# PSUM bank layout of the destination pass: key transposes, match products, places and scores

A Trainium2 kernel in raw Bass, reviewed for correctness before it was run.

## The reference

~~~python
import numpy as np
import jax
import jax.numpy as jnp
def _softmax(x, axis=-1):
    return jax.nn.softmax(x, axis=axis)
def _gelu(x):
    return jax.nn.gelu(x, approximate=True)
def _silu(x):
    return jax.nn.silu(x)
def _sigmoid(x):
    return jax.nn.sigmoid(x)
def _layernorm(x, axis=-1, eps=1e-05):
    m = jnp.mean(x, axis=axis, keepdims=True)
    v = jnp.var(x, axis=axis, keepdims=True)
    return (x - m) / jnp.sqrt(v + eps)
def _scatter_add(tgt, idx, src, axis=0):
    return tgt.at[idx].add(src)
def _segment_sum(src, seg, n):
    return jax.ops.segment_sum(src, seg, n)
kernel_name = 'mk_gnn_preln_d2_gnn_r8_c65a3f'
def setup_inputs(seed: int=0):
    np.random.seed(seed)
    _w = jnp.asarray
    def _rec_inputs():
        import jax
        import jax.numpy as jnp
        _gk = jax.random.key(seed)
        x = -0.000202 + 1 * jax.random.normal(jax.random.fold_in(_gk, 1), (12500, 128), jnp.float32)
        _s = jax.random.randint(jax.random.fold_in(_gk, 2), (100000,), 0, 12500, jnp.int32)
        _d = jax.random.randint(jax.random.fold_in(_gk, 3), (100000,), 0, 12500, jnp.int32)
        _loop = jnp.arange(12500, dtype=jnp.int32)
        src = jnp.concatenate([_s, _d, _loop])
        dst = jnp.concatenate([_d, _s, _loop])
        _o = jnp.argsort(dst, stable=True)
        src = src[_o]
        dst = dst[_o]
        edge_attr_128 = -5.16925e-05 + 1.00005 * jax.random.normal(jax.random.fold_in(_gk, 11), (212500, 128), jnp.float32)
        return (x, src, dst, edge_attr_128)
    x, src, dst, edge_attr_128 = _rec_inputs()
    def _L0_gnn_setup():
        import jax, jax.numpy as jnp
        import numpy as np
        N_NODES = 6250
        N_EDGES = 200000
        IN_F = 128
        HEADS = 4
        HEAD_DIM = 32
        NEG_SLOPE = 0.2
        key = jax.random.key(seed)
        k1, k2, k3, k4 = jax.random.split(key, 4)
        x = jax.random.normal(k1, (N_NODES, IN_F), dtype=jnp.float32)
        edge_index = jax.random.randint(k2, (2, N_EDGES), 0, N_NODES, dtype=jnp.int64)
        W = jax.random.normal(k3, (HEADS * HEAD_DIM, IN_F), dtype=jnp.float32) * (1.0 / np.sqrt(IN_F))
        a = jax.random.normal(k4, (HEADS, 2 * HEAD_DIM), dtype=jnp.float32) * (1.0 / np.sqrt(2 * HEAD_DIM))
        return {'x': x, 'edge_index': edge_index, 'W': W, 'a': a}
    _L0_gnn_all = _L0_gnn_setup()
    _L0_gnn_in = {k: v for k, v in _L0_gnn_all.items() if k in ('W', 'a')}
    del _L0_gnn_all
    def _L1_gnn_setup():
        import jax, jax.numpy as jnp
        import numpy as np
        N_NODES = 6250
        N_EDGES = 100000
        HIDDEN = 128
        key = jax.random.key(seed)
        ks = jax.random.split(key, 6)
        h = jax.random.normal(ks[0], (N_NODES, HIDDEN), dtype=jnp.float32)
        edge_indices = jax.random.randint(ks[1], (2, N_EDGES), 0, N_NODES, dtype=jnp.int64)
        edge_attr = jax.random.normal(ks[2], (N_EDGES, HIDDEN), dtype=jnp.float32)
        scale = 1.0 / np.sqrt(3 * HIDDEN)
        W_weight = jax.random.normal(ks[3], (3 * HIDDEN, HIDDEN), dtype=jnp.float32) * scale
        b_weight = jnp.zeros((HIDDEN,), dtype=jnp.float32)
        W_gate = jax.random.normal(ks[4], (3 * HIDDEN, HIDDEN), dtype=jnp.float32) * scale
        b_gate = jnp.zeros((HIDDEN,), dtype=jnp.float32)
        return {'h': h, 'edge_indices': edge_indices, 'edge_attr': edge_attr, 'W_weight': W_weight, 'b_weight': b_weight, 'W_gate': W_gate, 'b_gate': b_gate}
    _L1_gnn_all = _L1_gnn_setup()
    _L1_gnn_in = {k: v for k, v in _L1_gnn_all.items() if k in ('W_weight', 'b_weight', 'W_gate', 'b_gate')}
    del _L1_gnn_all
    return {'x': x, 'src': src, 'dst': dst, 'edge_attr_128': edge_attr_128, 'L0_gnn_W': _L0_gnn_in['W'], 'L0_gnn_a': _L0_gnn_in['a'], 'L1_gnn_W_weight': _L1_gnn_in['W_weight'], 'L1_gnn_b_weight': _L1_gnn_in['b_weight'], 'L1_gnn_W_gate': _L1_gnn_in['W_gate'], 'L1_gnn_b_gate': _L1_gnn_in['b_gate']}
def reference(x, src, dst, edge_attr_128, L0_gnn_W, L0_gnn_a, L1_gnn_W_weight, L1_gnn_b_weight, L1_gnn_W_gate, L1_gnn_b_gate):
    import jax
    import jax.numpy as jnp
    def _L0_gnn_ref(x, edge_index, W, a):
        import jax, jax.numpy as jnp
        import numpy as np
        N_NODES = 6250
        N_EDGES = 200000
        IN_F = 128
        HEADS = 4
        HEAD_DIM = 32
        NEG_SLOPE = 0.2
        N = x.shape[0]
        h = (x @ W.T).reshape(N, HEADS, HEAD_DIM)
        src, dst = (edge_index[0], edge_index[1])
        a_src = a[:, :HEAD_DIM]
        a_dst = a[:, HEAD_DIM:]
        h_src = h[src]
        h_dst = h[dst]
        att = jnp.einsum('ehd,hd->eh', h_src, a_src) + jnp.einsum('ehd,hd->eh', h_dst, a_dst)
        att = jax.nn.leaky_relu(att, negative_slope=NEG_SLOPE)
        msgs = att[..., None] * h_src
        out = jax.ops.segment_sum(msgs, dst, num_segments=N)
        return out.reshape(N, HEADS * HEAD_DIM)
    def _L1_gnn_ref(h, edge_indices, edge_attr, W_weight, b_weight, W_gate, b_gate):
        import jax, jax.numpy as jnp
        import numpy as np
        N_NODES = 6250
        N_EDGES = 100000
        HIDDEN = 128
        row = edge_indices[0]
        col = edge_indices[1]
        edge_input = jnp.concatenate([h[row], h[col], edge_attr], axis=-1)
        messages = jax.nn.relu(edge_input @ W_weight + b_weight)
        gates = jax.nn.sigmoid(edge_input @ W_gate + b_gate)
        messages = messages * gates
        h_new = jax.ops.segment_sum(messages, row, num_segments=h.shape[0])
        return h_new
    edge_index = jnp.stack([src, dst])
    h = jnp.maximum(_layernorm(x, axis=-1), 0.0)
    x = x + _L0_gnn_ref(h, edge_index, L0_gnn_W, L0_gnn_a)
    h = jnp.maximum(_layernorm(x, axis=-1), 0.0)
    x = x + _L1_gnn_ref(h, edge_index, edge_attr_128, L1_gnn_W_weight, L1_gnn_b_weight, L1_gnn_W_gate, L1_gnn_b_gate)
    return x
_drawn_inputs = setup_inputs
def setup_inputs(seed=0):
    import zlib
    import numpy as np
    out = dict(_drawn_inputs(seed))
    spreads = {'L1_gnn_b_weight': (0.0, 0.1), 'L1_gnn_b_gate': (0.0, 0.1)}
    factors = {}
    for name, (base, spread) in spreads.items():
        noise = np.random.default_rng([zlib.crc32(name.encode()), seed]).standard_normal(out[name].shape)
        drawn = base * np.exp(spread * noise) if base else spread * noise
        out[name] = jnp.asarray(drawn.astype(out[name].dtype))
    for name, factor in factors.items():
        out[name] = (out[name] * factor).astype(out[name].dtype)
    return out
~~~

## The kernel before

This version failed with a data race:

~~~text
PsumBankConflict: PSUM bank conflict (core 0): Activation READ(ps) and the earlier PE WRITE(ps) both use PSUM bank 2, partitions 0-31, and nothing orders them: the earlier instruction is PE instruction #774 and engine Activation is only synchronized with PE instructions through #762. Two engines may not access one 2048-byte PSUM bank within the same 32-partition quadrant at the same time, reads included and whether or not their bytes overlap (here partitions 0-127 on PE and 0-127 on Activation): the bank is one single-ported RAM per partition and the hardware does not arbitrate. On trn2 the NEFF runs to completion and NRT reports TRAINIUM_NC_ERROR_TYPE_PSUM_COLLISION (NRT_EXEC_COMPLETED_WITH_ERR, code 1004), a colliding read can return corrupted data and a colliding Activation or DVE write is mostly dropped; measured for every pairing of a PE write, an Activation read or write and a DVE read or write in one block, clean across quadrants and across banks. Order the two with a semaphore wait, or put them on different banks. (neuron-cc's scheduler fences such pairs, in a pass concourse does not run; Tile serializes the accesses to each PSUM bank.)
Prior Instruction I-2229 :  PE Matmult out=[dt.float32@ps_set+1408:[[4096, 128], [1, 128]]] in=[dt.bfloat16@ident_b_set:[[128, 128], [1, 128]], dt.bfloat16@hot_set+1408:[[4096, 128], [1, 128]]] start_tensor_calc=True stop_tensor_calc=True tile_size=(128, 128) tile_position=(0, 0)  update:S[turned_ps]++1
[cut]
~~~

Parts that the change does not touch are left out, as marked.

~~~python
from contextlib import ExitStack
import concourse.bass as bass
from concourse import mybir
P = 128
F = 128
HEADS, HD = 4, 32
J = 8
GE = J * P
U = 4
C = 4
PN = 125
NT = C * PN
TW = F + HEADS
YW = 2 * F + 8
XU = 4
B = 32
NODES_IN_BUCKET = 16
EPS = 1e-5
SLOPE = 0.2
FAR = -8.0
H = P // 2
LOW = 512
MIDDLE = 209 * LOW
ALU = mybir.AluOpType
ACT = mybir.ActivationFunctionType
AX = mybir.AxisListType
# ... lines 27 to 29 left out
def gnn_kernel(nc, x, src, dst, edge_attr, W, a, W_weight, b_weight, W_gate, b_gate, out):
    N, E = x.shape[0], src.shape[0]
    G = -(-E // (GE * U)) * U
    PAD = N + P
    PAD_SRC = -(-N // P) * P
    FULL, REST = E // GE, E % GE
    CH = [(k, min(P, G - k)) for k in range(0, G, P)]
    PADDED = [k for k, (g0, n) in enumerate(CH) if g0 + n > FULL]
    T = N // NT
    WINDOWS = -(-N // P)
    GU = G // U
    GC = G + U
    TAIL = (G + 1) * GE - E
    KH = 2 * G + 2
    ZERO = -(-N // GU // 2) * 2
# ... lines 45 to 47 left out
    with ExitStack() as ctx:
        def sb(name, shape, dt=F32):
            return ctx.enter_context(nc.sbuf_tensor(name, shape, dt))
        def sem(name):
            return ctx.enter_context(nc.semaphore(name))
        def sems(name, n):
            return [sem(f"{name}{i}") for i in range(n)]
        def dram(name, shape, dt=F32):
            return nc.dram_tensor(name, shape, dt, kind="Internal").ap()
        table0 = dram("table0", [N + P, TW])
        score_dst = dram("score_dst", [N + P, 3 * HEADS], BF16)
        x1 = dram("x1", [N + P, F])
        late = dram("late", [N + P, F])
# ... lines 61 to 70 left out
        ident = sb("ident", [P, P])
        ident_b = sb("ident_b", [P, P], BF16)
        before_b = sb("before_b", [P, 4, P], BF16)
        before_3 = sb("before_3", [B, 4, B])
        ones = sb("ones", [P, P])
# ... lines 76 to 79 left out
        eps = sb("eps", [P, 1])
        less_three = sb("less_three", [P, 1])
        tail = sb("tail", [P, 4, YW])
        w0 = sb("w0", [P, F])
        a_diag = sb("a_diag", [P, 2 * HEADS])
        w0t = sb("w0t", [P, TW + HEADS])
        w_nodes = sb("w_nodes", [P, 4 * F])
        w_edge = sb("w_edge", [P, 2 * F])
        bias_row = sb("bias_row", [1, 2 * F])
        bias = sb("bias", [P, 2 * F])
        srcf = sb("srcf", [P, GC, J])
        dstf = sb("dstf", [P, GC, J])
# ... lines 92 to 114 left out
        hot = sb("hot", [P, U, 4 * B * J], BF16)
        hot_t = sb("hot_t", [P, 2, J, P], BF16)
        earlier = sb("earlier", [P, J, P], BF16)
        picked = sb("picked", [P, J, B])
        xt = sb("xt", [P, XU, C, F])
        stats = sb("stats", [P, XU, C, 6])
# ... lines 121 to 125 left out
        t0 = sb("t0", [P, XU, C, TW])
        sd0 = sb("sd0", [P, XU, C, 3, HEADS], BF16)
        sd_rest = sb("sd_rest", [P, XU, C, HEADS])
        sidx = sb("sidx", [P, U, J], I32)
        sdw = sb("sdw", [P, U, 3 * HEADS], BF16)
        nodes_w = sb("nodes_w", [P, U, 2 * F])
        ea = sb("ea", [P, U, J * F])
        gat = sb("gat", [P, U, J * TW])
        rows = sb("rows", [P, U, J, YW])
        rel = sb("rel", [P, U, J])
        rel_b = sb("rel_b", [P, J], BF16)
        above = sb("above", [P, J])
        inside = sb("inside", [P, J])
        shift = sb("shift", [P, J])
        lin = sb("lin", [P, J, HEADS])
        to_edge = sb("to_edge", [P, 2, GE])
        to_node = sb("to_node", [P, 2, GE])
        msg = sb("msg", [P, 2, GE])
        x1w = sb("x1w", [P, F])
        x1o = sb("x1o", [P, F])
        ps = ctx.enter_context(nc.psum_tensor("ps", [P, 8, 512], F32))
        spread = ps[:, 0:2, :]
        iota_ps = ps[:, 5, 0:P]
        iota_m_ps = ps[:, 5, P + J * HEADS:P + J * HEADS + 2 * B]
        att = ps[:, 5, P:P + J * HEADS].rearrange("p (j h) -> p j h", j=J)
        tp = ps[:, 6, :]
        hot_r = hot[:].rearrange("p t (r b j) -> p t r b j", r=4, b=B)
        hot_j = hot[:].rearrange("p t (j r b) -> p t j r b", j=J, r=4)
        to_edge_b = to_edge[:, 0, :].bitcast(BF16)[:, 0:GE]
        ab = rows[:].rearrange("p s j f -> p s (j f)")[:, :, 0:2 * C * 2 * F].rearrange(
            "p s (h c f) -> p s h c f", h=2, c=C)
        flat_gat = gat[:].rearrange("p s f -> p (s f)")
        eat = flat_gat[:, 0:4 * 4 * P].rearrange("p (r h n) -> p r h n", r=2, h=2)
        pre = flat_gat[:, 0:2 * J * 2 * F].rearrange("p (r j f) -> p r j f", r=2, j=J)
        sig = ea[:, 0:2, :].rearrange("p r (j f) -> p r j f", j=J)
        by_src = to_node[:].rearrange("p r n -> p (r n)").rearrange("p (s u a n) -> p s u a n", s=U, u=J // 2, a=2)
        sums = [xn[:, k, 0, :] for k in range(4)]
        HALVES = ((0, 0), (0, 1), (1, 0), (1, 1))
        def prep_int(k):
            return rows[:, k].rearrange("p j f -> p (j f)")[:, 0:2 * GE].bitcast(I32).rearrange(
                "p (s e) -> p s e", s=2)
        def prep_real(k, s):
            return ea[:, 2 * k + s, :]
        diag = to_edge[:, 0, 0:4 * P].rearrange("p (c n) -> p c n", c=4)
        same = to_edge[:, 1, 0:2 * P].rearrange("p (h n) -> p h n", h=2)
# ... lines 171 to 194 left out
        spread_up, to_edge_up = sems("spread_up", 2), sems("to_edge_up", 2)
        slot_up, msgs0, expanded = sem("slot_up"), sem("msgs0"), sem("expanded")
        gathered, sdw_in = sems("gathered", U), sems("sdw_in", U)
        dve0, to_node0 = sem("dve0"), sem("to_node0")
        acc_up, copied0 = sem("acc_up"), sem("copied0")
        x1_in, x1_st = sem("x1_in"), sem("x1_st")
        hot_up, turned_ps, turned_sb = sem("hot_up"), sem("turned_ps"), sem("turned_sb")
        counts_ps = sem("counts_ps")
        run_dve, digits_up = sem("run_dve"), sem("digits_up")
        equal_ps, earlier_up, places_ps, picked_up, pos_up = (
            sem("equal_ps"), sem("earlier_up"), sem("places_ps"), sem("picked_up"), sem("pos_up"))
        ea_in, bw_in = sems("ea_in", U), sems("bw_in", U)
        ea_tp, ea_t, z1_up, part_up = sem("ea_tp"), sem("ea_t"), sem("z1_up"), sem("part_up")
# ... lines 208 to 216 left out
        N_PADS, N_CONST = 1 + 2 * len(PADDED), 30 + 2 * len(PADDED)
        N_WEIGHT = 16 * (1 + 2 * HEADS + 6 + 2)
        def node_rows(table, t):
            return table[bass.ds(t * NT, NT), :].rearrange("(p c) f -> p (c f)", c=C)
        LAST, LC = 10, N // PN // 10
# ... lines 222 to 233 left out
        def _(sp):
# ... lines 235 to 245 left out
            sp.dma_start(w0[:], W).then_inc(weights, 16)
            for h in range(HEADS):
                for i in range(2):
                    sp.dma_start(a_diag[h * HD:(h + 1) * HD, i * HEADS + h:i * HEADS + h + 1],
                                 a[h:h + 1, i * HD:(i + 1) * HD].rearrange("o d -> d o")).then_inc(weights, 16)
            for i, w in enumerate((W_weight, W_gate)):
# ... lines 252 to 273 left out
            with sp.Fori(0, passes) as w:
                sp.wait_ge(pass_go[0], w + 1)
                sp.sem_inc(past_waits, 1)
                with sp.Fori(0, GU) as i:
                    sp.dma_start(late[bass.ds(i * ZERO, ZERO), :].rearrange("(p c) f -> p (c f)", c=2),
                                 zeros[0:ZERO // 2, :]).then_inc(zeroed, 16)
                    for s in range(U):
                        sp.wait_ge(expanded, U * (w * GU + i) + s + 1)
                        sp.sem_inc(past_waits, 1)
                        first = window_start(U * i + s)
# ... lines 284 to 288 left out
            def load_edges(g, s, n):
                whole, part = n // J, n % J
                if n == GE:
                    whole, part = P // 2, J
                last = whole + (P // 2 if n == GE else 1)
                rows_of = edge_attr[bass.ds(g * GE, n), :] if n else None
                if whole:
# ... lines 296 to 299 left out
                if part:
                    sp.dma_start(ea[whole:last, s, 0:part * F], rows_of[whole * J:n, :].rearrange(
                        "(p j) f -> p (j f)", j=part)).then_inc(ea_in[s], 16)
                else:
# ... lines 304 to 351 left out
        def _(pool):
# ... lines 353 to 363 left out
            const(nc.gpsimd.memset(eps[:], EPS))
            const(nc.gpsimd.memset(less_three[:], -3.0))
            const(nc.gpsimd.iota(iota_n[:], [[1, P]], base=0, channel_multiplier=0,
                                 allow_small_or_imprecise_dtypes=True))
# ... lines 368 to 384 left out
            const(nc.gpsimd.memset(before_b[:], 0.0))
            const(nc.gpsimd.affine_select(out=before_b[:], in_=before_b[:], pattern=[[0, 4], [1, P]],
                                          compare_op=ALU.is_gt, fill=FAR, base=0, channel_multiplier=-1))
            for d in range(2):
                const(nc.gpsimd.tensor_copy(iota_b[:, d], iota_n[:, 0:B].unsqueeze(2).to_broadcast([P, B, J])))
            const(nc.gpsimd.tensor_copy(ident_b[:], ident[:]))
            const(nc.gpsimd.memset(zeros[:], 0.0))
            for at, n, mask, less in ((0, B, LOW - 1, LOW // 2), (B, B, 0x3FFFF - (LOW - 1), MIDDLE), (2 * B, 2 * B, 0, 0)):
                const(nc.gpsimd.memset(masks[at:at + n, :], mask))
                const(nc.gpsimd.memset(middle[at:at + n, :], float(less)))
            const(nc.gpsimd.memset(tail[:], 0.0))
            const(nc.gpsimd.memset(tail[:, :, 2 * F:2 * F + 1], float(PAD_SRC)))
# ... lines 397 to 399 left out
            for s in range(XU):
                at = N + P // XU * s
                for table, empty, done in ((x1, zeros[0:P // XU, 0:F], x_stored),
                                           (score_dst, zeros[:].bitcast(BF16)[0:P // XU, 0:3 * HEADS], t_stored),
                                           (table_b, zeros[0:P // XU, :], t_stored)):
                    pool.dma_start(table[at:at + P // XU, :], empty).then_inc(done[s], 16)
            pool.dma_start(table_a[N:N + P, :], zeros[:]).then_inc(tails, 16)
            pool.dma_start(table0[N:N + P, :], zeros[:, 0:TW]).then_inc(tails, 16)
            per = TAIL // 4
            whole = per // 4
            for k in range(4):
                at = E + k * per
                pool.dma_start(parts[at:at + 4 * whole, :].rearrange("(p c) f -> p c f", c=4),
                               tail[0:whole, :, :]).then_inc(placed[k], 16)
                pool.dma_start(parts[at + 4 * whole:at + per, :].rearrange("(p c) f -> p c f", p=1),
                               tail[0:1, 0:per % 4, :]).then_inc(placed[k], 16)
            def store_x(t, s):
# ... lines 417 to 515 left out
        def _(pe):
            pe.wait_ge(consts, N_CONST)
            pe.wait_ge(weights, N_WEIGHT)
            pe.transpose(ps[:, 0, 0:F], w0[:], ident[:])
            pe.matmul(ps[:, 1, 0:2 * HEADS], w0[:], a_diag[:], start=True, stop=True)
            pe.matmul(ps[:, 2, 0:2 * F], ones[0:1, :], bias_row[:], start=True, stop=True).then_inc(w_ps, 1)
            pe.wait_ge(prep_diag, 1)
# ... lines 523 to 566 left out
            def node_products(layer, t, s):
                n = t + layer * T
                pe.wait_ge(node_ht, n + 1)
                if layer == 0:
                    pe.wait_ge(node_out, t + 1)
                wt, width = (w0t, TW + HEADS) if layer == 0 else (w_nodes, 4 * F)
                for c in range(C):
                    if layer == 1 and c % 2 == 0:
# ... lines 575 to 583 left out
                node_turned(layer, 0, 0)
                with pe.Fori(0, T // XU) as i:
                    for s in range(XU):
                        node_turned(layer, XU * i + s + 1, (s + 1) % XU)
                        node_products(layer, XU * i + s, s)
                node_products(layer, T - 1, 0)
            def spread_rel(phase, f):
                pe.wait_ge(rel_b_up[phase], f)
                for j in range(J):
                    mmi = pe.matmul(spread[:, j // 4, (j % 4) * P:(j % 4 + 1) * P],
                                    rel_b[:, j:j + 1].to_broadcast([P, P]), ident_b[:], start=True, stop=True)
                mmi.then_inc(spread_up[phase], 1)
            nodes(0)
            pe.wait_ge(node_out, T + 1)
            passes = pe.value_load(passes_i[0:1, 0, 2:3], min_val=1, max_val=WINDOWS)
            def find_places(s, q):
                pe.wait_ge(earlier_up, 2 * q + 2)
                for j in range(J):
                    at = ps[:, 7, (J + j) * B:(J + j + 1) * B]
                    pe.matmul(at, hot_t[:, s % 2, j, :], digits[:, s % 2, j, :], start=True, stop=False)
                    mmi = pe.matmul(at, earlier[:, j, :], ones_b[:], start=False, stop=True)
                mmi.then_inc(places_ps, 1)
            def turn_keys(s, q):
                pe.wait_ge(hot_up, q + 1)
                for j in range(J):
                    twice = hot_j[:, s, j].rearrange("p r b -> p (r b)")
                    pe.matmul(ps[:, 2 + j // 4, (j % 4) * P:(j % 4 + 1) * P], twice, ident_b[:],
                              start=True, stop=True).then_inc(turned_ps, 1)
                    mmi = pe.matmul(ps[:, 7, j * B:J * B], twice,
                                    hot_j[:, s, j, 2, :].unsqueeze(1).to_broadcast([P, J - j, B]),
                                    start=(j == 0), stop=(j == J - 1), skip_group_check=True)
                mmi.then_inc(counts_ps, 1)
            def sum_messages(s, q):
                pe.wait_ge(to_node0, q + 1)
                pe.wait_ge(copied0, q + 2)
                pe.wait_ge(msgs0, q + 1)
                out_ps = ps[:, 4, 0:F]
                for j in range(J):
                    mmi = pe.matmul(out_ps, to_node[:, s % 2, j * P:(j + 1) * P],
                                    msg[:, s % 2, j * F:(j + 1) * F], start=(j == 0), stop=(j == J - 1))
                mmi.then_inc(acc_up, 1)
            def match_keys(s, q):
                pe.wait_ge(turned_sb, 2 * q + 2)
                for h in range(2):
                    pe.matmul(ps[:, 2 + h, :], ident_b[:], before_b[:].rearrange("p t n -> p (t n)"),
                              start=True, stop=False, skip_group_check=True)
                    for j in range(4 * h, 4 * h + 4):
                        mmi = pe.matmul(ps[:, 2 + h, (j % 4) * P:(j % 4 + 1) * P], hot_t[:, s % 2, j, :],
                                        hot_t[:, s % 2, j, :], start=False, stop=(j % 4 == 3), skip_group_check=True)
                    mmi.then_inc(equal_ps, 1)
            def by_dst_step(s, q, turn, w, first):
                if s > 0 or not first:
                    pe.wait_ge(digits_up, q)
                    turn_keys((s - 1) % U, q - 1)
                    sum_messages((s - 1) % U, q - 1)
                    if s > 1 or not first:
                        pe.wait_ge(picked_up, q)
                        find_places((s - 2) % U, q - 2)
                pe.wait_ge(to_edge_up[0], q + 1)
                pe.wait_ge(sdw_in[s], 16 * (turn + 1))
                for j in range(J):
                    for k in range(3):
                        mmi = pe.matmul(ps[:, 6, j * HEADS:(j + 1) * HEADS], to_edge_b[:, j * P:(j + 1) * P],
                                        sdw[:, s, k * HEADS:(k + 1) * HEADS], start=(k == 0), stop=(k == 2))
                mmi.then_inc(expanded, 1)
                spread_rel(0, q + w + 2)
                if s > 0 or not first:
                    match_keys((s - 1) % U, q - 1)
            with pe.Fori(0, passes) as w:
                spread_rel(0, w * G + w + 1)
                for s in range(U):
                    by_dst_step(s, w * G + s, w * GU, w, True)
                with pe.Fori(0, GU - 1) as i:
                    turn = pe.snap(w * GU + i + 1)
                    for s in range(U):
                        by_dst_step(s, U * turn + s, turn, w, False)
                q = w * G + G
                pe.wait_ge(digits_up, q)
                turn_keys(U - 1, q - 1)
                sum_messages(U - 1, q - 1)
                pe.wait_ge(picked_up, q)
# ... lines 665 to 728 left out
            def sum_rows(s, q):
                pe.wait_ge(copied2, 2 * q + 2)
                for u in range(J // 2):
                    if u % 2 == 0:
                        pe.wait_ge(m_up, 2 * q + u // 2 + 5)
                    for a in range(2):
                        at = (u // 2 * 4 + 2 * a + u % 2) * F
                        mmi = pe.matmul(ps[a * H:(a + 1) * H, 2 + a, 0:F], by_src[:, s, u, a, :],
                                        msg[:, s % 2, at:at + F], start=(u == 0), stop=(u == J // 2 - 1))
                mmi.then_inc(sum_up, 1)
            def by_src_step(s, q, turn, first):
# ... lines 740 to 755 left out
        def _(act):
# ... lines 757 to 764 left out
            def root(n, s):
                act.wait_ge(node_var, n + 1)
                nc.scalar.activation(std[0:PN, s, :], mv[0:PN, s, :, 1], ACT.Sqrt,
                                     bias=eps[0:PN, :]).then_inc(node_std, 1)
            def relu_out(layer, t, s):
                act.wait_ge(node_tp, t + layer * T + 1)
                nc.scalar.activation(ht[:, s % 2], tp[:, 0:NT], ACT.Relu).then_inc(node_ht, 1)
            def outs(layer, t, i, s):
                act.wait_ge(t_stored[s], 32 * (i + slot_rounds(s, layer) + 1))
                if layer == 0:
                    act.wait_ge(node_ps, t + 1)
                    nc.scalar.activation(t0[0:PN, s], ps[0:PN, 0:C, 0:TW], ACT.Copy)
                    nc.scalar.activation(sd0[0:PN, s, :, 0, :], ps[0:PN, 0:C, TW:TW + HEADS], ACT.Copy)
                    nc.scalar.activation(sd_rest[0:PN, s], ps[0:PN, 0:C, TW:TW + HEADS], ACT.Copy).then_inc(node_out, 1)
                    return
                for h in range(2):
                    act.wait_ge(half_up, 2 * t + h + 1)
                    nc.scalar.activation(ab[0:PN, s, 0, 2 * h], ps[0:PN, 2 * h, 0:2 * F], ACT.Copy).then_inc(a_first, 1)
                    act.wait_ge(b_first, 2 * t + h + 1)
                    nc.scalar.activation(ab[0:PN, s, 0, 2 * h + 1], ps[0:PN, 2 * h + 1, 0:2 * F],
                                         ACT.Copy).then_inc(a_second, 1)
            def nodes(layer):
                def step(t, i, s, last=False):
                    relu_out(layer, t + 1, s + 1)
                    if not last:
                        root(t + 2 + layer * T, (s + 2) % XU)
                    outs(layer, t, i, s)
# ... lines 792 to 796 left out
                        step(XU * i + s, i, s)
                for s in range(XU):
                    step(T - 1 - XU + s, T // XU - 1, s, last=s == XU - 1)
                outs(layer, T - 1, T // XU, 0)
            nodes(0)
            act.wait_ge(nodes_done, 1)
            act.wait_ge(windows_known, 2)
            passes = act.value_load(passes_i[0:1, 0, 2:3], min_val=1, max_val=WINDOWS)
            with act.Fori(0, passes) as w:
                act.wait_ge(pass_go[0], w + 1)
                act.sem_inc(past_waits, 1)
                with act.Fori(0, GU) as i:
                    turn = act.snap(w * GU + i)
                    for s in range(U):
                        q = U * turn + s
                        act.sem_inc(past_waits, 1)
                        first = act.value_load(win_i[0:1, bass.ds(U * i + s, 1)], min_val=0, max_val=N)
                        for h in range(2):
                            act.wait_ge(turned_ps, 8 * q + 4 * h + 4)
                            nc.scalar.activation(hot_t[:, s % 2, 4 * h:4 * h + 4, :].rearrange("p j e -> p (j e)"),
                                                 ps[:, 2 + h, :], ACT.Copy).then_inc(turned_sb, 1)
                        act.wait_ge(x1_st, 16 * (q + 1))
                        act.sem_inc(past_waits, 1)
                        act.dma_start(x1w[:], x1[bass.ds(first, P), :]).then_inc(x1_in, 16)
                        for h in range(2):
                            act.wait_ge(equal_ps, 2 * q + h + 1)
                            nc.scalar.activation(earlier[:, 4 * h:4 * h + 4, :].rearrange("p j e -> p (j e)"),
                                                 ps[:, 2 + h, :], ACT.Relu, bias=less_three[:]).then_inc(earlier_up, 1)
                        act.wait_ge(copied0, q + 3)
                        act.dma_start(x1[bass.ds(first, P), :], x1o[:]).then_inc(x1_st, 16)
                act.wait_ge(x1_st, 16 * (w * G + G + 1))
                act.sem_inc(pass_done[0], 1)
            nodes(1)
            def evict_turned(s, q):
                for h in range(2):
                    act.wait_ge(ea_tp, 2 * q + h + 1)
                    nc.scalar.activation(eat[:, s % 2, h, :], ps[:, 2 + h, :], ACT.Copy).then_inc(ea_t, 1)
            def evict_rows(s, q, turn):
                act.wait_ge(placed[s], 16 * J * turn + 32)
                for k in range(4):
                    act.wait_ge(z1_up, 4 * U + 4 * q + k + 1)
                    nc.scalar.activation(rows[:, s, 2 * k:2 * k + 2, 0:2 * F],
                                         ps[:, 4 + k, :].rearrange("p (j f) -> p j f", j=2),
                                         ACT.Copy).then_inc(part_up, 1)
            with act.Fori(0, passes) as w:
                evict_turned(0, w * G)
# ... lines 843 to 855 left out
            def evict_edges(s, q):
                act.wait_ge(to_edge_ps, q + 1)
                act.wait_ge(z2_up, 4 * q + 4)
                nc.scalar.activation(to_edge[:, s % 2, 0:512], ps[:, s % 2, :], ACT.Copy).then_inc(to_edge2, 1)
            def gate(s, q):
                for h in range(2):
# ... lines 862 to 864 left out
            def evict_sums(s, q):
                act.wait_ge(sum_up, q + 5)
                act.wait_ge(sums_added, q + 1)
                for a in range(2):
                    nc.scalar.activation(sums[s][a * H:(a + 1) * H, :], ps[a * H:(a + 1) * H, 2 + a, 0:F],
                                         ACT.Copy).then_inc(copied2, 1)
            def by_src_step(s, q, first):
                evict_edges(s, q)
# ... lines 873 to 895 left out
        def _(dve):
            dve.sem_inc(expanded, U)
            dve.sem_inc(picked_up, 2)
            dve.sem_inc(digits_up, 1)
# ... lines 900 to 930 left out
            nc.vector.tensor_copy(w0t[:, 0:F], ps[:, 0, 0:F]).then_inc(w_sb, 1)
            nc.vector.tensor_copy(w0t[:, F:TW + HEADS], ps[:, 1, 0:2 * HEADS]).then_inc(w_sb, 1)
            nc.vector.tensor_copy(bias[:], ps[:, 2, 0:2 * F]).then_inc(w_sb, 1)
            dve.wait_ge(prep_ps, 1)
            def passes_of(k, spans, bits):
# ... lines 936 to 993 left out
            link(nc.vector.tensor_copy(total[:, 1, :], total[:, 0, :]))
            at, d = 1, 1
            while d < B:
                link(nc.vector.tensor_copy(total[:, 3 - at, 0:d], total[:, at, 0:d]))
                link(nc.vector.tensor_tensor(total[:, 3 - at, d:B], total[:, at, d:B], total[:, at, 0:B - d], ALU.add))
                at, d = 3 - at, 2 * d
            link(nc.vector.tensor_copy(total[:, 3 - at, :], total[:, at, :]))
            dve.sem_inc(first_up, 1)
            dve.wait_ge(first_ps, 1)
# ... lines 1003 to 1040 left out
            def node_outs(t, i, s):
                dve.wait_ge(t_stored[s], 32 * (i + slot_rounds(s, 1) + 1))
                for h in range(2):
                    dve.wait_ge(half_up, 2 * t + h + 1)
                    nc.vector.tensor_tensor(ab[0:PN, s, 1, 2 * h + 1], ps[0:PN, 2 * h + 1, 2 * F:4 * F], bias[0:PN, :],
                                            ALU.add).then_inc(b_first, 1)
                    dve.wait_ge(a_first, 2 * t + h + 1)
                    nc.vector.tensor_tensor(ab[0:PN, s, 1, 2 * h], ps[0:PN, 2 * h, 2 * F:4 * F], bias[0:PN, :],
                                            ALU.add).then_inc(b_second, 1)
            def split_scores(t, s):
# ... lines 1051 to 1058 left out
            def nodes(layer):
                def step(i, s, last=False, first=False):
                    if not last:
                        normalise(layer, XU * i + s + 2, (i + 1) if s >= XU - 2 else i, (s + 2) % XU)
                    if layer == 0 and not first:
# ... lines 1064 to 1073 left out
                for s in range(XU):
                    step(T // XU - 1, s, last=s == XU - 1)
                if layer == 0:
                    split_scores(T - 2, (T - 2) % XU)
# ... lines 1078 to 1080 left out
            def windows(phase, w, done):
                to, to_i, at, step = (win_src, win_src_i, start_src, H) if phase == 2 else (win, win_i, start, P)
                dve.wait_ge(pass_done[phase], done)
                nc.vector.tensor_scalar(to[:], at[:], float(N), None, ALU.min).then_inc(pass_dve[phase], 1)
                dve.wait_ge(pass_dve[phase], 3 * w + 1)
                nc.vector.tensor_copy(to_i[:], to[:]).then_inc(pass_dve[phase], 1)
                nc.vector.tensor_scalar(at[:], at[:], float(step), None, ALU.add).then_inc(pass_dve[phase], 1)
                dve.wait_ge(pass_dve[phase], 3 * w + 3)
                dve.sem_inc(pass_go[phase], 1)
# ... lines 1090 to 1093 left out
                    rel_up[phase], 1)
            def by_node(to):
                return nc.vector.tensor_scalar(to, spread.rearrange("p b n -> p (b n)"), iota_p[:],
                                               None, ALU.is_equal)
            def by_edge(s, iota):
                return nc.vector.tensor_tensor(to_node[:, s % 2, :].rearrange("p (j n) -> p j n", j=J),
                                               iota.unsqueeze(1).to_broadcast([P, J, P]),
                                               rel[:, s % U, :].unsqueeze(2).to_broadcast([P, J, P]), ALU.is_equal)
            def dst_of(g):
                return dstf[:, bass.ds(g, 1), :].rearrange("p g j -> p (g j)")
            nodes(0)
            link(nc.vector.tensor_copy(start[:], base[:]))
            link(nc.vector.tensor_copy(iota_ps, iota_n[:]))
            link(nc.vector.tensor_copy(iota_m_ps, iota_m[:, 0:2].rearrange("p r n -> p (r n)")))
            def next_gather(s, g):
                nc.vector.tensor_copy(sidx[:, s, :], src_i[:, bass.ds(g, 1), :].rearrange(
                    "p g j -> p (g j)")).then_inc(slot_up, 1)
            def pick(s, q, g):
                nc.vector.tensor_tensor(picked[:], ps[:, 7, J * B:2 * J * B].rearrange("p (j b) -> p j b", j=J),
                                        hot_j[:, s, :, 2, :], ALU.mult).then_inc(picked_up, 1)
                dve.wait_ge(picked_up, q + 3)
                nc.vector.tensor_reduce(pos[:, bass.ds(g, 1), :].rearrange("p g j -> p (g j)"), picked[:], AX.X,
                                        ALU.add).then_inc(pos_up, 1)
            def split_run(s, q, w):
                dve.wait_ge(run_dve, 3 * q + w + 1)
                nc.vector.tensor_tensor(run[:, 1:J + 1, :], ps[:, 7, 0:J * B].rearrange("p (j b) -> p j b", j=J),
                                        run[:, 0:1, :].to_broadcast([P, J, B]), ALU.add).then_inc(run_dve, 1)
                dve.wait_ge(run_dve, 3 * q + w + 2)
                nc.vector.tensor_tensor(run_parts[:], run[:, 0:J, :], masks[:].unsqueeze(1).to_broadcast([P, J, B]),
                                        ALU.bitwise_and).then_inc(run_dve, 1)
                dve.wait_ge(run_dve, 3 * q + w + 3)
                nc.vector.tensor_scalar(digits[:, s % 2], run_parts[:], middle[:], None, ALU.subtract).then_inc(
                    digits_up, 1)
                nc.vector.tensor_copy(run[:, 0, :], run[:, J, :]).then_inc(run_dve, 1)
            def messages(s, q, turn):
                row = gat[:, s, :].rearrange("p (j f) -> p j f", j=J)
                dve.wait_ge(expanded, U + q + 1)
                dve.wait_ge(gathered[s], 16 * J * (turn + 1))
                nc.vector.tensor_tensor(lin[:], ps[:, 6, 0:J * HEADS].rearrange(
                    "p (j h) -> p j h", j=J), row[:, :, F:TW], ALU.add).then_inc(dve0, 1)
                dve.wait_ge(dve0, 2 * q + 1)
                nc.vector.scalar_tensor_tensor(att, lin[:], SLOPE, lin[:], ALU.mult, ALU.max).then_inc(dve0, 1)
                dve.wait_ge(dve0, 2 * q + 2)
                nc.vector.tensor_tensor(
                    msg[:, s % 2, :].rearrange("p (j h d) -> p j h d", j=J, h=HEADS),
                    row[:, :, 0:F].rearrange("p j (h d) -> p j h d", h=HEADS),
                    att.unsqueeze(3).to_broadcast([P, J, HEADS, HD]), ALU.mult).then_inc(msgs0, 1)
            def add_sums(q):
                dve.wait_ge(acc_up, q + 1)
                dve.wait_ge(x1_in, 16 * (q + 1))
                nc.vector.tensor_tensor(x1o[:], ps[:, 4, 0:F], x1w[:], ALU.add).then_inc(copied0, 1)
            def by_dst_step(s, q, g, turn, w, first):
                f = q + w
                last = s > 0 or not first
                if last:
                    messages((s - 1) % U, q - 1, turn if s > 0 else turn - 1)
                    dve.wait_ge(msgs0, q)
                    next_gather((s - 1) % U, g - 1 + U)
                dve.wait_ge(spread_up[0], f + 1)
                by_node(to_edge_b).then_inc(to_edge_up[0], 1)
                relative(0, dst_of(g + 1), g + 1, s + 1)
                if last:
                    dve.wait_ge(counts_ps, q)
                    split_run((s - 1) % U, q - 1, w)
                one_hot(s, g).then_inc(hot_up, 1)
                dve.wait_ge(rel_up[0], f + 1)
                dve.wait_ge(copied0, q + 1)
                by_edge(s, iota_ps).then_inc(to_node0, 1)
                if s > 1 or not first:
                    dve.wait_ge(places_ps, q - 1)
                    pick((s - 2) % U, q - 2, g - 2)
                if last:
                    add_sums(q - 1)
            with dve.Fori(0, passes) as w:
                windows(0, w, 2 * w + 1)
                nc.vector.tensor_copy(run[:, 0, :], run0[:]).then_inc(run_dve, 1)
                relative(0, dst_of(0), 0, 0)
                for s in range(U):
                    next_gather(s, s)
                for s in range(U):
                    by_dst_step(s, w * G + s, s, w * GU, w, True)
                with dve.Fori(0, GU - 1) as i:
                    turn = dve.snap(w * GU + i + 1)
                    for s in range(U):
                        by_dst_step(s, U * turn + s, U * i + U + s, turn, w, False)
                q = w * G + G
                messages(U - 1, q - 1, w * GU + GU - 1)
# ... lines 1181 to 1194 left out
            with dve.Fori(0, passes) as w:
# ... lines 1196 to 1199 left out
                with dve.Fori(0, GU) as i:
                    turn = dve.snap(w * GU + i)
                    for s in range(U):
                        q = U * turn + s
                        g = U * i + s
                        f = q + w
                        at = rel[:, s, :]
                        dve.wait_ge(rel_up[1], f + 1)
                        nc.vector.tensor_scalar(above[:], at, 0.0, None, ALU.is_ge).then_inc(dve1, 1)
                        dve.wait_ge(to_edge_up[1], f + 1)
                        nc.vector.tensor_tensor(shift[:], pos[:, bass.ds(g, 1), :].rearrange("p g j -> p (g j)"),
                                                dump_k[:], ALU.subtract).then_inc(dve1, 1)
                        relative(1, dst_of(g + 1), g + 1, s + 1)
                        dve.wait_ge(dve1, 4 * q + 1)
                        nc.vector.scalar_tensor_tensor(inside[:], at, float(P), above[:], ALU.is_lt,
                                                       ALU.mult).then_inc(dve1, 1)
                        dve.wait_ge(dve1, 4 * q + 3)
# ... lines 1217 to 1252 left out
            def by_src_step(s, q, g, turn, first):
                compare(s, q, g, turn)
                last = s > 0 or not first
                if last:
                    dve.wait_ge(m_up, 2 * q)
                for h in range(2):
                    if last:
                        add_rows((s - 1) % U, q - 1, 2 * h)
                        add_rows((s - 1) % U, q - 1, 2 * h + 1)
# ... lines 1262 to 1283 left out
_INS = ["x", "src", "dst", "edge_attr_128", "L0_gnn_W", "L0_gnn_a", "L1_gnn_W_weight", "L1_gnn_b_weight",
        "L1_gnn_W_gate", "L1_gnn_b_gate"]
def kernel(**inputs):
# ... lines 1287 to 1292 left out
    for name in _INS:
        v = _np.ascontiguousarray(inputs[name])
        arrays[f"in_{name}"] = v
        args.append(nc.dram_tensor(f"in_{name}", v.shape, _mybir.dt.from_np(v.dtype), kind="ExternalInput").ap())
    shape = arrays["in_x"].shape
    args.append(nc.dram_tensor("out_x", shape, _mybir.dt.float32, kind="ExternalOutput").ap())
# ... lines 1299 to 1302 left out
~~~

## The change

The destination pass runs a software pipeline over edge groups, with TensorE, ScalarE and VectorE sharing PSUM. The change gives each stage a bank layout in which one engine's reads do not meet TensorE's next writes. The eight key turns become bf16 transposes that fit in bank 2, the two match products move to banks 3 and 6, and the places and attention scores join the message sums in bank 4. An extra wait on `expanded` in the vector step holds its bank 4 reads of the places and message sums until that step's scores are written.

~~~diff
--- before.py
+++ after.py
@@ -148,8 +148,10 @@
         iota_ps = ps[:, 5, 0:P]
         iota_m_ps = ps[:, 5, P + J * HEADS:P + J * HEADS + 2 * B]
         att = ps[:, 5, P:P + J * HEADS].rearrange("p (j h) -> p j h", j=J)
         tp = ps[:, 6, :]
+        SCORES = F + J * B
+        turned_b = ps[:, 2, :].bitcast(BF16).rearrange("p (j e) -> p j e", j=J)
         hot_r = hot[:].rearrange("p t (r b j) -> p t r b j", r=4, b=B)
         hot_j = hot[:].rearrange("p t (j r b) -> p t j r b", j=J, r=4)
         to_edge_b = to_edge[:, 0, :].bitcast(BF16)[:, 0:GE]
         ab = rows[:].rearrange("p s j f -> p s (j f)")[:, :, 0:2 * C * 2 * F].rearrange(
@@ -598,18 +600,17 @@
             passes = pe.value_load(passes_i[0:1, 0, 2:3], min_val=1, max_val=WINDOWS)
             def find_places(s, q):
                 pe.wait_ge(earlier_up, 2 * q + 2)
                 for j in range(J):
-                    at = ps[:, 7, (J + j) * B:(J + j + 1) * B]
+                    at = ps[:, 4, F + j * B:F + (j + 1) * B]
                     pe.matmul(at, hot_t[:, s % 2, j, :], digits[:, s % 2, j, :], start=True, stop=False)
                     mmi = pe.matmul(at, earlier[:, j, :], ones_b[:], start=False, stop=True)
                 mmi.then_inc(places_ps, 1)
             def turn_keys(s, q):
                 pe.wait_ge(hot_up, q + 1)
                 for j in range(J):
                     twice = hot_j[:, s, j].rearrange("p r b -> p (r b)")
-                    pe.matmul(ps[:, 2 + j // 4, (j % 4) * P:(j % 4 + 1) * P], twice, ident_b[:],
-                              start=True, stop=True).then_inc(turned_ps, 1)
+                    pe.transpose(turned_b[:, j, :], twice, ident_b[:]).then_inc(turned_ps, 1)
                     mmi = pe.matmul(ps[:, 7, j * B:J * B], twice,
                                     hot_j[:, s, j, 2, :].unsqueeze(1).to_broadcast([P, J - j, B]),
                                     start=(j == 0), stop=(j == J - 1), skip_group_check=True)
                 mmi.then_inc(counts_ps, 1)
@@ -624,12 +625,12 @@
                 mmi.then_inc(acc_up, 1)
             def match_keys(s, q):
                 pe.wait_ge(turned_sb, 2 * q + 2)
                 for h in range(2):
-                    pe.matmul(ps[:, 2 + h, :], ident_b[:], before_b[:].rearrange("p t n -> p (t n)"),
+                    pe.matmul(ps[:, 3 + 3 * h, :], ident_b[:], before_b[:].rearrange("p t n -> p (t n)"),
                               start=True, stop=False, skip_group_check=True)
                     for j in range(4 * h, 4 * h + 4):
-                        mmi = pe.matmul(ps[:, 2 + h, (j % 4) * P:(j % 4 + 1) * P], hot_t[:, s % 2, j, :],
+                        mmi = pe.matmul(ps[:, 3 + 3 * h, (j % 4) * P:(j % 4 + 1) * P], hot_t[:, s % 2, j, :],
                                         hot_t[:, s % 2, j, :], start=False, stop=(j % 4 == 3), skip_group_check=True)
                     mmi.then_inc(equal_ps, 1)
             def by_dst_step(s, q, turn, w, first):
                 if s > 0 or not first:
@@ -642,9 +643,9 @@
                 pe.wait_ge(to_edge_up[0], q + 1)
                 pe.wait_ge(sdw_in[s], 16 * (turn + 1))
                 for j in range(J):
                     for k in range(3):
-                        mmi = pe.matmul(ps[:, 6, j * HEADS:(j + 1) * HEADS], to_edge_b[:, j * P:(j + 1) * P],
+                        mmi = pe.matmul(ps[:, 4, SCORES + j * HEADS:SCORES + (j + 1) * HEADS], to_edge_b[:, j * P:(j + 1) * P],
                                         sdw[:, s, k * HEADS:(k + 1) * HEADS], start=(k == 0), stop=(k == 2))
                 mmi.then_inc(expanded, 1)
                 spread_rel(0, q + w + 2)
                 if s > 0 or not first:
@@ -811,18 +812,18 @@
                         q = U * turn + s
                         act.sem_inc(past_waits, 1)
                         first = act.value_load(win_i[0:1, bass.ds(U * i + s, 1)], min_val=0, max_val=N)
                         for h in range(2):
-                            act.wait_ge(turned_ps, 8 * q + 4 * h + 4)
-                            nc.scalar.activation(hot_t[:, s % 2, 4 * h:4 * h + 4, :].rearrange("p j e -> p (j e)"),
-                                                 ps[:, 2 + h, :], ACT.Copy).then_inc(turned_sb, 1)
+                            act.wait_ge(turned_ps, 8 * q + 8)
+                            nc.scalar.activation(hot_t[:, s % 2, 4 * h:4 * h + 4, :], turned_b[:, 4 * h:4 * h + 4, :],
+                                                 ACT.Copy).then_inc(turned_sb, 1)
                         act.wait_ge(x1_st, 16 * (q + 1))
                         act.sem_inc(past_waits, 1)
                         act.dma_start(x1w[:], x1[bass.ds(first, P), :]).then_inc(x1_in, 16)
                         for h in range(2):
                             act.wait_ge(equal_ps, 2 * q + h + 1)
                             nc.scalar.activation(earlier[:, 4 * h:4 * h + 4, :].rearrange("p j e -> p (j e)"),
-                                                 ps[:, 2 + h, :], ACT.Relu, bias=less_three[:]).then_inc(earlier_up, 1)
+                                                 ps[:, 3 + 3 * h, :], ACT.Relu, bias=less_three[:]).then_inc(earlier_up, 1)
                         act.wait_ge(copied0, q + 3)
                         act.dma_start(x1[bass.ds(first, P), :], x1o[:]).then_inc(x1_st, 16)
                 act.wait_ge(x1_st, 16 * (w * G + G + 1))
                 act.sem_inc(pass_done[0], 1)
@@ -1108,9 +1109,9 @@
             def next_gather(s, g):
                 nc.vector.tensor_copy(sidx[:, s, :], src_i[:, bass.ds(g, 1), :].rearrange(
                     "p g j -> p (g j)")).then_inc(slot_up, 1)
             def pick(s, q, g):
-                nc.vector.tensor_tensor(picked[:], ps[:, 7, J * B:2 * J * B].rearrange("p (j b) -> p j b", j=J),
+                nc.vector.tensor_tensor(picked[:], ps[:, 4, F:F + J * B].rearrange("p (j b) -> p j b", j=J),
                                         hot_j[:, s, :, 2, :], ALU.mult).then_inc(picked_up, 1)
                 dve.wait_ge(picked_up, q + 3)
                 nc.vector.tensor_reduce(pos[:, bass.ds(g, 1), :].rearrange("p g j -> p (g j)"), picked[:], AX.X,
                                         ALU.add).then_inc(pos_up, 1)
@@ -1128,9 +1129,9 @@
             def messages(s, q, turn):
                 row = gat[:, s, :].rearrange("p (j f) -> p j f", j=J)
                 dve.wait_ge(expanded, U + q + 1)
                 dve.wait_ge(gathered[s], 16 * J * (turn + 1))
-                nc.vector.tensor_tensor(lin[:], ps[:, 6, 0:J * HEADS].rearrange(
+                nc.vector.tensor_tensor(lin[:], ps[:, 4, SCORES:SCORES + J * HEADS].rearrange(
                     "p (j h) -> p j h", j=J), row[:, :, F:TW], ALU.add).then_inc(dve0, 1)
                 dve.wait_ge(dve0, 2 * q + 1)
                 nc.vector.scalar_tensor_tensor(att, lin[:], SLOPE, lin[:], ALU.mult, ALU.max).then_inc(dve0, 1)
                 dve.wait_ge(dve0, 2 * q + 2)
@@ -1158,8 +1159,10 @@
                 one_hot(s, g).then_inc(hot_up, 1)
                 dve.wait_ge(rel_up[0], f + 1)
                 dve.wait_ge(copied0, q + 1)
                 by_edge(s, iota_ps).then_inc(to_node0, 1)
+                if last:
+                    dve.wait_ge(expanded, U + q + 1)
                 if s > 1 or not first:
                     dve.wait_ge(places_ps, q - 1)
                     pick((s - 2) % U, q - 2, g - 2)
                 if last:
~~~

## The check

The check is the build for the chip, then a run in the instruction-level simulator with its race detector on. The run must end, and the outputs must be finite and agree with the reference within bounds. The ways it can end:

A. it passes
B. a data race: two accesses to the same memory (SBUF, PSUM or DRAM) that nothing orders, a PSUM bank conflict among them
C. a semaphore race: a wait that different increments can meet, or an increment or clear that is not ordered with a wait and can change what the wait sees
D. deadlock or hang: instructions wait on each other for ever, whether the build finds the cycle, the simulator stops, or the run times out
E. NaN or inf turns up in an output or on the way
F. wrong values: finite, but they differ from the reference by more than the check allows
G. a read of memory that was never written or still holds another tile's data, or an access out of bounds
H. the build refuses the kernel: no space, an operand or instruction that the hardware rules do not allow, or a check of the builder such as low-precision accumulation
I. the chip stops the program with an error

## The review, before the run

The old fault was `turn_keys(q)` writing banks 2 and 3 before anything waited for ScalarE's `earlier` read of the previous match. The banks are taken in turn below.

**Bank 2.** `turned_b` is 8 x 128 bf16, exactly 2 KiB. Input, identity and output are all bf16, and each output run is even and aligned. ScalarE waits for `8 * q + 8`, so all eight transposes have landed. `match_keys` waits for `turned_sb` 2q+2 before the next `turn_keys`. Safe.

**Banks 3 and 6.** PE writes and ScalarE reads after `equal_ps`. The next `match_keys` follows a `find_places` that waits for `earlier_up`. The old score users of bank 6 are gone. `tp` in `nodes(0)` is closed by `node_out`, and in `nodes(1)` it comes after the last `earlier_up`. Safe.

**Bank 7.** It now holds only counts. `split_run(q-1)` raises `digits_up` to q+1, and the next `turn_keys` waits for that. Safe.

**Bank 4, steady loop.** In step q PE writes sums(q-1), places(q-2) and scores(q).
- `messages(q-1)` reads the scores after `expanded >= U+q`. `sum_messages(q-1)` waits for `msgs0 >= q`, so that read comes first.
- `pick(q-2)` and `add_sums(q-1)` now wait for `expanded >= U+q+1`, which puts them after scores(q).
- The next bank 4 write is `sum_messages(q)`, which waits for `copied0 >= q+2`. With the apparent starting value of 2, that is `add_sums(q-1)`. Safe.

**Accumulation bits.** The three kinds of group in bank 4 run one after another on PE and each closes. A `start=True` clears bits and leaves data alone, so finished sums survive.

**Deadlock.** scores(q) needs `to_edge_up` q+1, raised earlier in the same vector step. It also needs `msgs0` q, `picked_up` q from step q-1, and `earlier_up` 2q-2, which does not depend on this step's new wait. The s=1 first step also works, because `sum_messages(0)` needs only `messages(0)`, `by_edge(0)` and the starting counts.

**Values.** A transpose gives the same bits as the old identity product, and the column offsets 128:384 and 384:416 agree between writer and reader.

**Least trusted: the end of each pass.** Let Q = w*G+G. PE runs `sum_messages(U - 1, q - 1)`, then `pe.wait_ge(picked_up, q)`. The listing stops there. What must follow is `find_places(Q-2)`, `match_keys(Q-1)` and a last `find_places(Q-1)`. No scores follow, so the new wait has no counterpart, and the change edits nothing there on either engine.

All of these sums and places now share bank 4. VectorE still has to do `pick(Q-2)`, `add_sums(Q-1)` and `pick(Q-1)`.
- If the tail keeps the step's order, `pick(Q-2)` raises `picked_up` to Q+1, which is the natural gate for `find_places(Q-1)`. Its other gates are `earlier_up >= 2Q` and the digits, and neither depends on `add_sums(Q-1)`. PE may then write columns 128:384 while VectorE reads columns 0:128 of the same bank and quadrants.
- If `add_sums(Q-1)` comes first, with no wait on PE but `acc_up >= Q`, it meets `find_places(Q-2)` instead.
- Both picks before the addition, or an added `copied0` wait on PE, would be ordered.

Before the change, places lived in bank 7 and sums in bank 4, so the tail needed no such edge. The Trainium skill's PSUM page says different columns of one bank and quadrant still collide.

The source pass is not touched. Its bank turns, such as `a_first` and `b_first` in `nodes(1)`, look designed for this rule, but the earlier run stopped before reaching it.

Chances: A 0.28, B 0.59, C 0.02, D 0.03, E 0.01, F 0.04, G 0.01, H 0.02, I 0.00.

Forecast: B

## The result

The version failed with a data race.

~~~text
PsumBankConflict: PSUM bank conflict (core 0): PE WRITE(ps) and the earlier DVE READ(ps) both use PSUM bank 4, partitions 0-31, and nothing orders them: the earlier instruction is DVE instruction #4057 and engine PE is only synchronized with DVE instructions through #4055. Two engines may not access one 2048-byte PSUM bank within the same 32-partition quadrant at the same time, reads included and whether or not their bytes overlap (here partitions 0-127 on DVE and 0-127 on PE): the bank is one single-ported RAM per partition and the hardware does not arbitrate. On trn2 the NEFF runs to completion and NRT reports TRAINIUM_NC_ERROR_TYPE_PSUM_COLLISION (NRT_EXEC_COMPLETED_WITH_ERR, code 1004), a colliding read can return corrupted data and a colliding Activation or DVE write is mostly dropped; measured for every pairing of a PE write, an Activation read or write and a DVE read or write in one block, clean across quadrants and across banks. Order the two with a semaphore wait, or put them on different banks. (neuron-cc's scheduler fences such pairs, in a pass concourse does not run; Tile serializes the accesses to each PSUM bank.)
Prior Instruction I-6539 : DVE TensorTensor wait:S[x1_in]>=R[DVE_tmp_6536] out=[dt.float32@x1o_set:[[128, 128], [1, 128]]] in=[dt.float32@ps_set+2048:[[4096, 128], [1, 128]], dt.float32@x1w_set:[[128, 128], [1, 128]]] op=AluOpType.add  update:S[copied0]++1
Current Instruction I-2941 :  PE Matmult wait:S[earlier_up]>=R[PE_tmp_2925] out=[dt.float32@ps_set+2176:[[4096, 128], [1, 32]]] in=[dt.bfloat16@digits_set+256:[[512, 128], [1, 32]], dt.bfloat16@hot_t_set+1024:[[2048, 128], [1, 128]]] start_tensor_calc=True stop_tensor_calc=False tile_size=(128, 128) tile_position=(0, 0) 
~~~

## The repair

A later version passed the same check. Against the failing version:

~~~diff
--- before.py
+++ after.py
@@ -661,18 +661,19 @@
                 q = w * G + G
                 pe.wait_ge(digits_up, q)
                 turn_keys(U - 1, q - 1)
                 sum_messages(U - 1, q - 1)
                 pe.wait_ge(picked_up, q)
                 find_places(U - 2, q - 2)
                 match_keys(U - 1, q - 1)
                 pe.wait_ge(digits_up, q + 1)
                 pe.wait_ge(picked_up, q + 1)
+                pe.wait_ge(copied0, q + 2)
                 find_places(U - 1, q - 1)
             nodes(1)
             pe.wait_ge(a_second, 2 * T + 2)
             pe.wait_ge(b_second, 2 * T + 2)
             def turn_edges(s, q, turn):
                 pe.wait_ge(ea_in[s], 32 * (turn + 1))
                 for h in range(2):
                     pe.wait_ge(ea_t, 2 * q + h + 1)
                     for j in range(4 * h, 4 * h + 4):
~~~

## Why

The fault is at the end of each destination pass. The change moved two products into one PSUM bank, and an ordering edge that the loop supplies is missing after the loop.

**The two accesses.** The vector read starts at `ps_set+2048`. A bank holds 512 columns, so this is bank 4, column 0, 128 columns wide, and the instruction updates `copied0`. That is `nc.vector.tensor_tensor(x1o[:], ps[:, 4, 0:F], x1w[:], ALU.add)` in `add_sums`.

The PE write starts at `ps_set+2176`, which is 128 columns later, and waits on `earlier_up`. That is the first matmul (j = 0) of `find_places`, whose target is now `at = ps[:, 4, F + j * B:F + (j + 1) * B]`. Its `hot_t_set+1024` is the second of two buffers of 8 x 128, so s is odd. The tail call `find_places(U - 1, q - 1)` has s = 3 and fits; `find_places(U - 2, q - 2)` has s = 2 and does not.

**Why the loop is ordered.** `add_sums(q-1)` comes after the new wait `dve.wait_ge(expanded, U + q + 1)`. PE raises that count after `find_places(q-2)`. In step q+1, PE runs `sum_messages(q)` before `find_places(q-1)`, and `sum_messages` waits for `copied0` q+2. The counts in the code fit a starting value of 2, so q+2 means that `add_sums(q-1)` is done.

**Why the tail is not.** Let Q = w*G+G. The last `sum_messages` is for Q-1, and its wait for Q+1 covers `add_sums(Q-2)` only. There is no `sum_messages(Q)` before `find_places(Q-1)`. The other gates do not cover `add_sums(Q-1)`:
- `digits_up` Q+1 is raised by `split_run(Q-1)`.
- `picked_up` starts at 2, so Q+1 is raised by `pick(Q-2)`.
- `earlier_up` 2Q is raised by ScalarE after its own wait for `copied0` reached Q+1, which again is `add_sums(Q-2)`.

So PE is free to write columns of bank 4 while VectorE may still be reading others. The message says that PE is synchronized with VectorE through #4055 while the read is #4057. That fits `pick`'s multiply, its reduce, then the addition, although the vector tail lines are left out and this order is inferred.

Before the change, places were in bank 7 and sums in bank 4, so the tail needed no such edge.

**The repair.** Its one added line is `pe.wait_ge(copied0, q + 2)` before `find_places(U - 1, q - 1)`. With q = Q this is the count that `add_sums(Q-1)` raises when it completes, exactly the edge that `sum_messages(Q)` would have given. It orders the read before the write, so it cures the fault and does not merely silence the check. The other lines in that hunk are unchanged context. Since nothing else changed and the check passed, the rest of the bank layout holds in that run.

The message does not say in which pass it fired; every pass has the same tail. Moving the places to another bank could also have separated the two accesses (not run).

## On a chip

Yes, if the two overlap in time: the PSUM page of the Trainium skill reports measured collisions for a TensorE write against a VectorE read in one bank and quadrant, even at different columns, with error 1004 and mostly wrong data in the reader. Here the reader is `add_sums`, so bad sums would go through `x1o` into `x1`. No chip run is shown, and whether the two instructions really meet in time there is not settled.

## The review in hindsight

The review was right, and it named the cause. The deciding step was to follow the steady loop past its last trip: "No scores follow, so the new wait has no counterpart, and the change edits nothing there on either engine." It then put numbers on the gate, "`pick(Q-2)` raises `picked_up` to Q+1, which is the natural gate for `find_places(Q-1)`", and saw that the other gates do not depend on `add_sums(Q-1)` either. The message shows that pair of accesses, and "an added `copied0` wait on PE" is the repair.

The tail lines were left out of the listing, so offering several possible orders was fair. The argument could have been made tighter from printed code: the loop's edge is the `copied0` wait inside `sum_messages`, and a tail without `sum_messages(Q)` lacks it unless a wait is written out.

## What to carry to other kernels

When results of several pipeline stages are moved into one PSUM bank, list every read and write of that bank and name what orders each neighbouring pair of accesses by different engines, disjoint columns included. Then do the list again for the drain after the loop: a wait that sits inside another stage's helper vanishes when the drain no longer calls that helper. A wait added to the loop on one engine calls for a look at the tail of every engine that uses the bank.
